# Clearing of the sorted-edge table in DRAM: whole-table zero fill replaced by a fill of the spare tail tiles plus indirect fills of each window's last tile

A Trainium2 kernel in raw Bass, reviewed for correctness before it was run.

## The reference

~~~python
import numpy as np
import jax
import jax.numpy as jnp
def _softmax(x, axis=-1):
    return jax.nn.softmax(x, axis=axis)
def _gelu(x):
    return jax.nn.gelu(x, approximate=True)
def _silu(x):
    return jax.nn.silu(x)
def _sigmoid(x):
    return jax.nn.sigmoid(x)
def _layernorm(x, axis=-1, eps=1e-05):
    m = jnp.mean(x, axis=axis, keepdims=True)
    v = jnp.var(x, axis=axis, keepdims=True)
    return (x - m) / jnp.sqrt(v + eps)
def _scatter_add(tgt, idx, src, axis=0):
    return tgt.at[idx].add(src)
def _segment_sum(src, seg, n):
    return jax.ops.segment_sum(src, seg, n)
kernel_name = 'mk_gnn_resnorm_d2_gnn_r32_40d893'
def setup_inputs(seed: int=0):
    np.random.seed(seed)
    _w = jnp.asarray
    def _rec_inputs():
        import jax
        import jax.numpy as jnp
        _gk = jax.random.key(seed)
        x = -0.0003713 + 1 * jax.random.normal(jax.random.fold_in(_gk, 1), (3125, 128), jnp.float32)
        src = jax.random.randint(jax.random.fold_in(_gk, 2), (100000,), 0, 3125, jnp.int32)
        dst = jnp.minimum((3125 * jax.random.uniform(jax.random.fold_in(_gk, 3), (100000,)) ** 2.0).astype(jnp.int32), 99999)
        _o = jnp.argsort(dst, stable=True)
        src = src[_o]
        dst = dst[_o]
        edge_attr_64 = -5.16925e-05 + 1.00005 * jax.random.normal(jax.random.fold_in(_gk, 11), (100000, 64), jnp.float32)
        edge_type_8 = jax.random.randint(jax.random.fold_in(_gk, 13), (100000,), 0, 8, jnp.int32)
        return (x, src, dst, edge_attr_64, edge_type_8)
    x, src, dst, edge_attr_64, edge_type_8 = _rec_inputs()
    def _L0_gnn_setup():
        import jax, jax.numpy as jnp
        import numpy as np
        N_NODES = 3125
        N_EDGES = 50000
        IN_CH = 128
        OUT_CH = 128
        EDGE_DIM = 64
        key = jax.random.key(seed)
        ks = jax.random.split(key, 7)
        x = jax.random.normal(ks[0], (N_NODES, IN_CH), dtype=jnp.float32)
        edge_index = jax.random.randint(ks[1], (2, N_EDGES), 0, N_NODES, dtype=jnp.int64)
        edge_attr = jax.random.normal(ks[2], (N_EDGES, EDGE_DIM), dtype=jnp.float32)
        lim1 = 1.0 / np.sqrt(IN_CH)
        W_lin = jax.random.uniform(ks[3], (IN_CH, OUT_CH), minval=-lim1, maxval=lim1, dtype=jnp.float32)
        b_lin = jax.random.uniform(ks[4], (OUT_CH,), minval=-lim1, maxval=lim1, dtype=jnp.float32)
        lim2 = 1.0 / np.sqrt(EDGE_DIM)
        W_edge = jax.random.uniform(ks[5], (EDGE_DIM, OUT_CH), minval=-lim2, maxval=lim2, dtype=jnp.float32)
        b_edge = jax.random.uniform(ks[6], (OUT_CH,), minval=-lim2, maxval=lim2, dtype=jnp.float32)
        return {'x': x, 'edge_index': edge_index, 'edge_attr': edge_attr, 'W_lin': W_lin, 'b_lin': b_lin, 'W_edge': W_edge, 'b_edge': b_edge}
    _L0_gnn_all = _L0_gnn_setup()
    _L0_gnn_in = {k: v for k, v in _L0_gnn_all.items() if k in ('W_lin', 'b_lin', 'W_edge', 'b_edge')}
    del _L0_gnn_all
    def _L1_gnn_setup():
        import jax, jax.numpy as jnp
        import numpy as np
        N = 3125
        E = 18750
        R = 8
        F = 128
        H = 128
        def rgcn_conv(x, src, dst, etype, W, root, bias):
            n, r = (x.shape[0], W.shape[0])
            msg = x[src]
            seg = dst * r + etype
            sums = jax.ops.segment_sum(msg, seg, num_segments=n * r)
            cnt = jax.ops.segment_sum(jnp.ones((src.shape[0],), dtype=x.dtype), seg, num_segments=n * r)
            h = (sums / jnp.maximum(cnt, 1.0)[:, None]).reshape(n, r, -1)
            return jnp.einsum('nrf,rfo->no', h, W) + x @ root + bias
        key = jax.random.key(seed)
        ks = jax.random.split(key, 12)
        s = 0.05
        x = jax.random.normal(ks[0], (N, F), dtype=jnp.float32)
        edge_index = jax.random.randint(ks[1], (2, E), 0, N, dtype=jnp.int64)
        edge_type = jnp.sort(jax.random.randint(ks[2], (E,), 0, R, dtype=jnp.int64))
        return {'x': x, 'edge_index': edge_index, 'edge_type': edge_type, 'W1': jax.random.normal(ks[3], (R, F, H), dtype=jnp.float32) * s, 'root1': jax.random.normal(ks[4], (F, H), dtype=jnp.float32) * s, 'b1': jax.random.normal(ks[5], (H,), dtype=jnp.float32) * s, 'W2': jax.random.normal(ks[6], (R, H, H), dtype=jnp.float32) * s, 'root2': jax.random.normal(ks[7], (H, H), dtype=jnp.float32) * s, 'b2': jax.random.normal(ks[8], (H,), dtype=jnp.float32) * s, 'W3': jax.random.normal(ks[9], (R, H, H), dtype=jnp.float32) * s, 'root3': jax.random.normal(ks[10], (H, H), dtype=jnp.float32) * s, 'b3': jax.random.normal(ks[11], (H,), dtype=jnp.float32) * s}
    _L1_gnn_all = _L1_gnn_setup()
    _L1_gnn_in = {k: v for k, v in _L1_gnn_all.items() if k in ('W1', 'root1', 'b1', 'W2', 'root2', 'b2', 'W3', 'root3', 'b3')}
    del _L1_gnn_all
    return {'x': x, 'src': src, 'dst': dst, 'edge_attr_64': edge_attr_64, 'edge_type_8': edge_type_8, 'L0_gnn_W_lin': _L0_gnn_in['W_lin'], 'L0_gnn_b_lin': _L0_gnn_in['b_lin'], 'L0_gnn_W_edge': _L0_gnn_in['W_edge'], 'L0_gnn_b_edge': _L0_gnn_in['b_edge'], 'L1_gnn_W1': _L1_gnn_in['W1'], 'L1_gnn_root1': _L1_gnn_in['root1'], 'L1_gnn_b1': _L1_gnn_in['b1'], 'L1_gnn_W2': _L1_gnn_in['W2'], 'L1_gnn_root2': _L1_gnn_in['root2'], 'L1_gnn_b2': _L1_gnn_in['b2'], 'L1_gnn_W3': _L1_gnn_in['W3'], 'L1_gnn_root3': _L1_gnn_in['root3'], 'L1_gnn_b3': _L1_gnn_in['b3']}
def reference(x, src, dst, edge_attr_64, edge_type_8, L0_gnn_W_lin, L0_gnn_b_lin, L0_gnn_W_edge, L0_gnn_b_edge, L1_gnn_W1, L1_gnn_root1, L1_gnn_b1, L1_gnn_W2, L1_gnn_root2, L1_gnn_b2, L1_gnn_W3, L1_gnn_root3, L1_gnn_b3):
    import jax
    import jax.numpy as jnp
    def _L0_gnn_ref(x, edge_index, edge_attr, W_lin, b_lin, W_edge, b_edge):
        import jax, jax.numpy as jnp
        import numpy as np
        N_NODES = 3125
        N_EDGES = 50000
        IN_CH = 128
        OUT_CH = 128
        EDGE_DIM = 64
        h = x @ W_lin + b_lin
        row, col = (edge_index[0], edge_index[1])
        x_j = h[col]
        msg = x_j + (edge_attr @ W_edge + b_edge)
        aggr = jax.ops.segment_sum(msg, row, num_segments=h.shape[0])
        return jax.nn.relu(aggr)
    def _L1_gnn_ref(x, edge_index, edge_type, W1, root1, b1, W2, root2, b2, W3, root3, b3):
        import jax, jax.numpy as jnp
        import numpy as np
        N = 3125
        E = 18750
        R = 8
        F = 128
        H = 128
        def rgcn_conv(x, src, dst, etype, W, root, bias):
            n, r = (x.shape[0], W.shape[0])
            msg = x[src]
            seg = dst * r + etype
            sums = jax.ops.segment_sum(msg, seg, num_segments=n * r)
            cnt = jax.ops.segment_sum(jnp.ones((src.shape[0],), dtype=x.dtype), seg, num_segments=n * r)
            h = (sums / jnp.maximum(cnt, 1.0)[:, None]).reshape(n, r, -1)
            return jnp.einsum('nrf,rfo->no', h, W) + x @ root + bias
        src, dst = (edge_index[0], edge_index[1])
        u = jax.nn.relu(rgcn_conv(x, src, dst, edge_type, W1, root1, b1))
        u = jax.nn.relu(rgcn_conv(u, src, dst, edge_type, W2, root2, b2))
        return rgcn_conv(u, src, dst, edge_type, W3, root3, b3)
    edge_index = jnp.stack([src, dst])
    x = _layernorm(x + _L0_gnn_ref(x, edge_index, edge_attr_64, L0_gnn_W_lin, L0_gnn_b_lin, L0_gnn_W_edge, L0_gnn_b_edge), axis=-1)
    x = _layernorm(x + _L1_gnn_ref(x, edge_index, edge_type_8, L1_gnn_W1, L1_gnn_root1, L1_gnn_b1, L1_gnn_W2, L1_gnn_root2, L1_gnn_b2, L1_gnn_W3, L1_gnn_root3, L1_gnn_b3), axis=-1)
    return x
_drawn_inputs = setup_inputs
def setup_inputs(seed=0):
    import zlib
    import numpy as np
    out = dict(_drawn_inputs(seed))
    spreads = {}
    factors = {}
    for name, (base, spread) in spreads.items():
        noise = np.random.default_rng([zlib.crc32(name.encode()), seed]).standard_normal(out[name].shape)
        drawn = base * np.exp(spread * noise) if base else spread * noise
        out[name] = jnp.asarray(drawn.astype(out[name].dtype))
    for name, factor in factors.items():
        out[name] = (out[name] * factor).astype(out[name].dtype)
    return out
~~~

## The kernel before

This version passed the check below.

Parts that the change does not touch are left out, as marked.

~~~python
from contextlib import ExitStack
import concourse.bass as bass
from concourse import mybir
F32 = mybir.dt.float32
F16 = mybir.dt.float16
I32 = mybir.dt.int32
ALU = mybir.AluOpType
ACT = mybir.ActivationFunctionType
AX = mybir.AxisListType
ET = mybir.EngineType
P = 128
D = 128
EA = 64
R = 8
EPS = 1e-5
CH = 8
CLAMPED = "a count of window starts at or before the tile, less one, cannot leave 0..NW-1"
def ds(start, size):
    return bass.ds(start, size)
def gnn_resnorm(nc, x, src, dst, edge_attr, edge_type, W_lin, b_lin, W_edge, b_edge, W1, root1, b1,
                W2, root2, b2, W3, root3, b3, out):
    N = x.shape[0]
    E = src.shape[0]
    NW = -(-N // P)
    LAST = N - (NW - 1) * P
    COLS = -(-E // (P * CH * 2)) * CH * 2
    FULL = E - (P - 1) * COLS
    EC = COLS // CH
    TC = -(-(E // P + NW) // CH)
    TILES = TC * CH
    HT = TILES // 2
    HC = COLS // 2
    SLOTS = TILES * P
    EA1 = EA + 1
    SUM = D + EA1
    META = 3
    PAY = EA + META
    FREE = 4095
    FREE_WIN = FREE >> 7
    CB = 11
    NB = 4
    LEAD = 14
    PACE = COLS * NB // (EC - LEAD) // NB * NB
    assert TC % NB == 1 and EC % 2 == 0 and (EC - LEAD) % NB == 0 and COLS % NB == 0 and NW % 2 == 1
    assert LEAD >= NB and FULL % CH == 0 and 0 < FULL
    assert FREE_WIN >= NW and COLS < 1 << CB and SLOTS >> CB < 64 and (N * R * P) >> CB < 1 << CB and (E + P - 1) < 1 << 24
    ctx = ExitStack()
    with ctx:
        def sb(name, shape, dt=F32):
            return ctx.enter_context(nc.sbuf_tensor(name, shape, dt))
        def sem(name):
            return ctx.enter_context(nc.semaphore(name))
        slot_rows = nc.dram_tensor("slot_rows", [SLOTS + COLS, PAY], F32).ap()
        y_table = [nc.dram_tensor(f"y_table{l}", [NW * P * R, D], F32).ap() for l in range(3)]
        slot_chunks = slot_rows[0:SLOTS, :].rearrange("(i k p) f -> i p k f", p=P, k=CH)
        y_rows = [y.rearrange("(n r) f -> n (r f)", r=R) for y in y_table]
        iota = sb("iota", [P, TILES])
        iota1 = sb("iota1", [P, P])
        iota_h = sb("iota_h", [P, TILES], F16)
        ones = sb("ones", [P, P])
        before = sb("before", [P, P])
        ident = sb("ident", [P, P])
        ident_h = sb("ident_h", [P, P], F16)
        half_h = sb("half_h", [P, P], F16)
        zeros = sb("zeros", [P, CH * PAY])
        eps = sb("eps", [P, 1])
        raw = sb("raw", [P, 3, COLS], I32)
        key = sb("key", [P, COLS], I32)
        key2 = sb("key2", [P, COLS], I32)
        win_h = sb("win_h", [P, COLS], F16)
        in_win = sb("in_win", [P, NW * COLS], F16)
        count_to = sb("count_to", [P, NW * COLS], F16)
        behind = sb("behind", [P, COLS])
        counts = sb("counts", [P, NW])
        tiles_i = sb("tiles_i", [P, NW], I32)
        base_i = sb("base_i", [P, NW], I32)
        tiles_f = sb("tiles_f", [P, NW])
        cum = sb("cum", [P, NW])
        start_tile = sb("start_tile", [P, 2, NW])
        base = sb("base", [P, NW])
        base_lo = sb("base_lo", [P, NW])
        base_hi = sb("base_hi", [P, NW])
        diag = sb("diag", [P, 2, 2, P], F16)
        start_col = sb("start_col", [NW, 1])
        started = sb("started", [NW, TILES])
        tile_win = sb("tile_win", [1, 2, TILES], I32)
        row_of = sb("row_of", [P, COLS], I32)
        meta = sb("meta", [P, COLS * META])
        pos_lo = sb("pos_lo", [P, COLS])
        pos_hi = sb("pos_hi", [P, COLS])
        code_lo = sb("code_lo", [P, COLS])
        code_hi = sb("code_hi", [P, COLS])
        dst_lo = sb("dst_lo", [P, COLS])
        dst_type = sb("dst_type", [P, COLS])
        ea_in = sb("ea_in", [P, 2, CH * EA])
        stage = sb("stage", [P, NB, CH * PAY])
        row_st = sb("row_st", [P, NB, CH], I32)
        slot_code = sb("slot_code", [P, TILES])
        slot_i = sb("slot_i", [P, TILES], I32)
        slot_k = sb("slot_k", [P, TILES], I32)
        slot_row = sb("slot_row", [P, TILES], I32)
        slot_used = sb("slot_used", [P, TILES])
        slot_lo = sb("slot_lo", [P, TILES])
        slot_type = sb("slot_type", [P, TILES])
        slot_w = sb("slot_w", [P, TILES])
        inv_cnt = sb("inv_cnt", [P, NW * R])
        sel_t = sb("sel_t", [P, CH * R])
        sel_tw = sb("sel_tw", [P, CH * R])
        w_sum = sb("w_sum", [P, CH])
        last_slots = sb("last_slots", [P, CH * (D + PAY)])
        idx_st = sb("idx_st", [P, NB, CH], I32)
        stats = sb("stats", [P, NW * 6])
        mv = sb("mv", [P, NW * 2])
# ... lines 114 to 119 left out
        CS = CH * (D + PAY)
# ... lines 121 to 123 left out
        h = late_a[:, 6144:6144 + NW * D]
        sort_h = late_a[:, 4096:4096 + NB * (4 * P + TILES + NW * R) // 2].bitcast(F16)
        cuts = [0]
        for width in (P, 2 * P, TILES, P, NW * R):
            cuts.append(cuts[-1] + NB * width)
        sel_lo, sel_lo_hi, sel_hi, sel_dst, sel_wt = (
            sort_h[:, a:z].rearrange("p (b m) -> p b m", b=NB) for a, z in zip(cuts, cuts[1:]))
        assert 4096 + (NB - 1) * CS <= 9344 and 4096 + cuts[-1] // 2 <= 9344
        sums = late_b[:, 0:NW * SUM]
        rooted = late_b[:, 0:NW * D]
        y_st = late_b[:, NW * D:NW * D + 2 * R * D].rearrange("p (b f) -> p b f", b=2)
        hT = late_b[:, NW * D + 2 * R * D:NW * D + 2 * R * D + 4 * P].rearrange("p (b f) -> p b f", b=2)
        nodes = late_b[:, 5760:5760 + NW * D]
        assert NW * D + 2 * R * D + 4 * P == 5760 and 5760 + NW * D <= NW * COLS // 2
        win_st = late_a[:, 9344:9344 + 2 * SUM].rearrange("p (b f) -> p b f", b=2)
        assert 6144 + NW * D == 9344 and 9344 + 2 * SUM <= NW * COLS // 2
        assert 2 * CH * P == 2048
        w_lin = sb("w_lin", [P, D])
        w_ea = sb("w_ea", [EA1, D])
        b_two = sb("b_two", [EA1, 2, D])
        WR = (R + 1) * D
        w_rel = [meta[:, 0:WR], meta[:, WR:2 * WR],
                 raw[:, :, :].rearrange("p a c -> p (a c)").bitcast(F32)[:, 0:WR]]
        bias = [sb(f"bias{l}", [P, D]) for l in range(3)]
        ps = ctx.enter_context(nc.psum_tensor("ps", [P, 8, 512], F32))
        ps_flat = ps[:, :, :].rearrange("p a b -> p (a b)")
        ACC = -(-NW * D // 512)
        TRN = [ps[:, 4 + half, 0:256].bitcast(F16) for half in range(2)]
        LOOK = ps[:, 6, 0:CH * R]
        assert ACC == 7 and 2 * SUM <= 512 and CH == 8
        names = ("tails_set iota_made zeros_made pool_const src_in dst_in type_in x_in w_in table_cleared "
                 "dve_step mask_made scan_made behind_made half_made rows_made counts_ready offsets_ready term_made term_added "
                 "start_turned started_made windows_made meta_made staged lo_picked codes_made "
                 "hi_picked sort_used slots_made slots_used idx_made sel_made picks_made turned "
                 "turned_copied pair_made tile_added looked looked_used w_step weighted "
                 "bias_made nodes_cleared chunk_begun n_staged h_staged n_turned n_copied n_made n_taken n_stat bn_step sd_made h_made h_turned "
                 "h_copied y_made y_taken_act y_taken_dve l_idx_made l_sel_made l_chunk_used "
                 "summed out_made out_in")
        S = {n: sem(n) for n in names.split()}
        ea_in_sem = [sem(f"ea_loaded{i}") for i in range(2)]
        scattered = [sem(f"scattered{i}") for i in range(NB)]
        slots_in = [sem(f"slots_in{i}") for i in range(NB)]
        gathered = [sem(f"gathered{i}") for i in range(NB)]
        l_gathered = [sem(f"l_gathered{i}") for i in range(2)]
        y_written = [sem(f"y_written{i}") for i in range(2)]
        NCONST = 8
        block = ctx.enter_context(nc.Block())
        def wait_used(eng, semaphore, value):
            if not (isinstance(value, int) and value == 0):
                eng.wait_ge(semaphore, value)
        def in_turns(eng, n, body, turns=2):
# ... lines 175 to 192 left out
        def _(sp):
            def edges(k, v, done):
                for p0, p1, n in ((0, 112, COLS), (112, 127, COLS), (127, 128, FULL)):
                    sp.dma_start(raw[p0:p1, k, 0:n],
                                 v[p0 * COLS:(p1 - 1) * COLS + n].rearrange("(p c) -> p c", c=n)
                                 ).then_inc(done, 16)
            sp.wait_ge(S["tails_set"], 1)
            edges(0, src, S["src_in"])
            edges(1, dst, S["dst_in"])
            edges(2, edge_type, S["type_in"])
            attr_by_col = bass.AP(tensor=edge_attr.tensor, offset=edge_attr.offset,
                                  ap=[[COLS * EA, P], [1, COLS * EA]])
            def load_attr(i, par, parts):
                sp.wait_ge(S["staged"], 3 * i + 3)
                for p0, p1 in parts:
                    sp.dma_start(ea_in[p0:p1, par, :], attr_by_col[p0:p1, ds(i * CH * EA, CH * EA)]
                                 ).then_inc(ea_in_sem[par], 32 // len(parts))
            for i in range(2):
                load_attr(i, i, ((0, P),))
            sp.wait_ge(S["zeros_made"], 1)
            sp.dma_start(slot_rows[0:SLOTS, :].rearrange("(p i) f -> p (i f)", p=P).rearrange(
                "p (i f) -> p i f", f=CH * PAY),
                zeros[:, :].unsqueeze(1).to_broadcast([P, TC, CH * PAY])).then_inc(S["table_cleared"], 16)
            with sp.Fori(1, FULL // CH // 2) as j:
                for par in range(2):
                    load_attr(2 * j + par, par, ((0, P),))
            with sp.Fori(FULL // CH // 2, EC // 2) as j:
                for par in range(2):
                    load_attr(2 * j + par, par, ((0, 112), (112, P - 1)))
            def load_x():
                sp.wait_ge(S["nodes_cleared"], 1)
                sp.dma_start(nodes[:, 0:(NW - 1) * D].rearrange("p (w f) -> p w f", f=D),
                             x[0:(NW - 1) * P, :].rearrange("(w p) f -> p w f", p=P)).then_inc(S["x_in"], 16)
                sp.dma_start(nodes[0:LAST, (NW - 1) * D:NW * D], x[(NW - 1) * P:N, :]).then_inc(S["x_in"], 16)
            def load_weights():
                sp.dma_start(w_lin[:, :], W_lin).then_inc(S["w_in"], 16)
                sp.dma_start(w_ea[0:EA, :], W_edge).then_inc(S["w_in"], 16)
                for i, b in enumerate((b_lin, b_edge)):
                    sp.dma_start(b_two[EA:EA1, i, :], b.rearrange("(a f) -> a f", a=1)).then_inc(S["w_in"], 16)
                for l, (W, root, b) in enumerate(((W1, root1, b1), (W2, root2, b2), (W3, root3, b3))):
                    sp.dma_start(w_rel[l][:, 0:R * D].rearrange("f (r o) -> f r o", r=R),
                                 W.rearrange("r f o -> f r o")).then_inc(S["w_in"], 16)
                    sp.dma_start(w_rel[l][:, R * D:(R + 1) * D], root).then_inc(S["w_in"], 16)
                    sp.dma_start(bias[l][:, :], b.rearrange("(a f) -> a f", a=1).to_broadcast([P, D])
                                 ).then_inc(S["w_in"], 16)
            load_x()
            for b in range(NB):
                sp.wait_ge(scattered[b], 16 * CH * -(-(EC - b) // NB))
            sp.wait_ge(S["sort_used"], COLS + NB)
            def load_slots(i, b, n):
                sp.wait_ge(S["slots_used"], i + 1)
                sp.dma_start(slots[b][:, :, D:D + PAY],
                             slot_chunks[ds(i, 1), :, :, :].squeeze(0)
                             ).then_inc(slots_in[b], 16)
                if isinstance(i, int) and i == NB - 1:
                    load_weights()
            in_turns(sp, TC, load_slots, NB)
            for l in range(3):
                def store_y(w, par, n):
# ... lines 252 to 259 left out
            sp.wait_ge(S["out_in"], 32)
        @block.gpsimd
        def _(pool):
            nc.gpsimd.memset(raw[:, :, FULL:COLS], FREE).then_inc(S["tails_set"], 1)
            nc.gpsimd.iota(iota[:, :], pattern=[[1, TILES]], base=0, channel_multiplier=0,
                           allow_small_or_imprecise_dtypes=True).then_inc(S["iota_made"], 1)
            nc.gpsimd.memset(zeros[:, :], 0.0).then_inc(S["zeros_made"], 1)
            nc.gpsimd.memset(ones[:, :], 1.0).then_inc(S["pool_const"], 1)
            nc.gpsimd.memset(meta[:, :], 1.0).then_inc(S["pool_const"], 1)
            nc.gpsimd.iota(iota_h[:, :], pattern=[[1, TILES]], base=0, channel_multiplier=0,
                           allow_small_or_imprecise_dtypes=True).then_inc(S["pool_const"], 1)
            nc.gpsimd.iota(iota1[:, :], pattern=[[1, P]], base=1, channel_multiplier=0,
                           allow_small_or_imprecise_dtypes=True).then_inc(S["pool_const"], 1)
            pool.wait_ge(S["pool_const"], 4)
            nc.gpsimd.affine_select(out=ident[:, :], in_=ones[:, :], compare_op=ALU.is_equal, fill=0.0, base=0,
                                    pattern=[[1, P]], channel_multiplier=-1).then_inc(S["pool_const"], 1)
            nc.gpsimd.affine_select(out=ident_h[:, :], in_=ones[:, :], compare_op=ALU.is_equal, fill=0.0,
                                    base=0, pattern=[[1, P]], channel_multiplier=-1
                                    ).then_inc(S["pool_const"], 1)
            nc.gpsimd.affine_select(out=before[:, :], in_=ones[:, :], compare_op=ALU.is_gt, fill=0.0, base=0,
                                    pattern=[[1, P]], channel_multiplier=-1).then_inc(S["pool_const"], 1)
            nc.gpsimd.memset(eps[:, :], EPS).then_inc(S["pool_const"], 1)
            pool.wait_ge(S["table_cleared"], 16)
            def scatter(i, b, n):
                pool.wait_ge(S["staged"], 3 * i + 9)
                pool.sem_inc(S["chunk_begun"], 1)
                for k in range(CH):
                    nc.gpsimd.indirect_dma_start(
                        out=slot_rows, out_offset=bass.IndirectOffsetOnAxis(ap=row_st[:, b, k:k + 1], axis=0),
                        in_=stage[:, b, PAY * k:PAY * (k + 1)], in_offset=None).then_inc(scattered[b], 16)
            in_turns(pool, EC, scatter, NB)
            def gather_x(i, b, n):
                pool.wait_ge(S["idx_made"], i + 1)
                pool.sem_inc(S["chunk_begun"], 1)
                for k in range(CH):
                    nc.gpsimd.indirect_dma_start(
                        out=slots[b][:, k, 0:D], out_offset=None, in_=x,
                        in_offset=bass.IndirectOffsetOnAxis(ap=idx_st[:, b, k:k + 1], axis=0)
                        ).then_inc(gathered[b], 16)
            in_turns(pool, TC, gather_x, NB)
            pool.wait_ge(S["tile_added"], TILES + CH)
            def stage_sums(w, par, n):
                pool.wait_ge(S["n_turned"], w + 1)
                nc.gpsimd.tensor_copy(win_st[:, par, :], sums[:, ds(w * SUM, SUM)]
                                      ).then_inc(S["n_staged"], 1)
            in_turns(pool, NW, stage_sums)
            for l in range(3):
                if l:
                    pool.wait_ge(S["h_made"], NW + ACC * l)
                def stage_h(w, par, n):
                    if l == 0:
                        pool.wait_ge(S["h_made"], w + 1)
                    pool.wait_ge(S["h_turned"], w + (l * NW + 1))
                    nc.gpsimd.tensor_copy(win_st[:, par, 0:D], (h if l else nodes)[:, ds(w * D, D)]
                                          ).then_inc(S["h_staged"], 1)
                in_turns(pool, NW, stage_h)
                pool.wait_ge(y_written[0], 16 * (NW // 2 + 1) * (l + 1))
                pool.wait_ge(y_written[1], 16 * (NW // 2) * (l + 1))
                def gather_y(i, par, n):
                    pool.wait_ge(S["l_idx_made"], i + (l * TC + 1))
                    pool.wait_ge(S["l_chunk_used"], i + (l * TC + 1))
                    pool.sem_inc(S["chunk_begun"], 1)
                    for k in range(CH):
                        nc.gpsimd.indirect_dma_start(
                            out=rows[:, par, k, :], out_offset=None, in_=y_table[l],
                            in_offset=bass.IndirectOffsetOnAxis(ap=idx_st[:, par, k:k + 1], axis=0)).then_inc(l_gathered[par], 16)
                in_turns(pool, TC, gather_y)
        @block.scalar
        def _(act):
# ... lines 329 to 332 left out
            def build_rows(i, par, loaded, b, n):
                act.wait_ge(ea_in_sem[par], 32 * loaded + 32)
                wait_used(act, scattered[b], 16 * CH * n)
                st = stage[:, b, :].rearrange("p (k f) -> p k f", f=PAY)
                copy(st[:, :, 0:EA], ea_in[:, par, :].rearrange("p (k f) -> p k f", f=EA)
                     ).then_inc(S["staged"], 1)
                if isinstance(i, int) and i == 0:
                    act.wait_ge(S["meta_made"], 1)
                copy(st[:, :, EA:PAY], meta[:, ds(i * CH * META, CH * META)].rearrange("p (k f) -> p k f", f=META)
                     ).then_inc(S["staged"], 1)
                if isinstance(i, int) and i == 0:
                    act.wait_ge(S["rows_made"], 1)
                copy(row_st[:, b, :], row_of[:, ds(i * CH, CH)]).then_inc(S["staged"], 1)
            def weigh_codes(c, b):
# ... lines 347 to 349 left out
                ins.then_inc(S["codes_made"], 1)
            act.wait_ge(S["pool_const"], NCONST)
            copy(half_h[:, :], ident[:, :], scale=0.5).then_inc(S["half_made"], 1)
            for i in range(LEAD):
                build_rows(i, i % 2, i // 2, i % NB, i // NB)
# ... lines 355 to 383 left out
            for l in range(3):
# ... lines 385 to 394 left out
                def edge_idx(i, par, n):
                    wait_used(act, l_gathered[par], 16 * CH * n + 16 * CH * l * (TC // 2 + 1 - par))
                    copy(idx_st[:, par, :], slot_row[:, ds(i * CH, CH)]).then_inc(S["l_idx_made"], 1)
                in_turns(act, TC, edge_idx)
            root_of_var(1)
        @block.tensor
        def _(pe):
# ... lines 402 to 406 left out
            def clear(banks):
                for b in banks:
                    nc.tensor.matmul(ps[:, b, :], zeros[:, 0:P], zeros[:, 0:512],
                                     start=True, stop=False, skip_group_check=True)
            def add(o, a, b):
                return nc.tensor.matmul(o, a, b, start=False, stop=False, skip_group_check=True)
            def whole(o, a, b):
                return nc.tensor.matmul(o, a, b, start=True, stop=True, skip_group_check=True)
            def windows(k, i):
# ... lines 416 to 418 left out
                return w
            pe.wait_ge(S["pool_const"], NCONST)
            pe.wait_ge(S["zeros_made"], 1)
            pe.wait_ge(S["half_made"], 1)
            zeros_h = zeros[:, 0:P // 2].bitcast(F16)
# ... lines 424 to 451 left out
            def sort_column(c, b, n):
                pe.wait_ge(S["codes_made"], c + 1)
                pe.wait_ge(S["hi_picked"], c + 1)
                for q in range(2):
                    for s in range(2):
                        add(ps[:, 2 * q + s, 0:HT], sel_lo_hi[:, b, q * P:(q + 1) * P],
                            sel_hi[:, b, s * HT:(s + 1) * HT])
                add(ps[:, 4, 0:NW * R], sel_dst[:, b, :], sel_wt[:, b, :]).then_inc(S["sort_used"], 1)
            in_turns(pe, COLS, sort_column, NB)
            pe.wait_ge(S["slots_made"], 1)
            def general(i, b, n):
# ... lines 463 to 487 left out
                pe.sem_inc(S["slots_used"], 1)
            in_turns(pe, TC, general, NB)
            pe.wait_ge(S["bias_made"], 1)
            pe.wait_ge(S["w_in"], 16 * 13)
            def turn_sums(w, par, n):
                pe.wait_ge(S["n_staged"], w + 1)
                nc.tensor.transpose(ps[:, par, 0:P], win_st[:, par, 0:D], ident[:, :])
                nc.tensor.transpose(ps[0:EA1, par, P:2 * P], win_st[:, par, D:SUM], ident[:, :]
                                    ).then_inc(S["n_turned"], 1)
            def node_sums(w, par, n):
# ... lines 498 to 503 left out
            for l in range(3):
                def turn_h(w, par, n):
                    pe.wait_ge(S["h_staged"], w + (l * NW + 1))
                    nc.tensor.transpose(ps[:, par, 0:P], win_st[:, par, 0:D], ident[:, :]
                                        ).then_inc(S["h_turned"], 1)
                def make_y(w, par, n):
# ... lines 510 to 521 left out
                def relational(i, par, n):
                    w = windows(1, i)
                    pe.wait_ge(S["l_sel_made"], i + (l * TC + 1))
                    pe.wait_ge(l_gathered[par], 16 * CH * n + 16 * CH * (l * (TC // 2 + 1 - par) + 1))
                    for k in range(CH):
                        m = add(ps_flat[:, ds(w[k] * D, D)], sel_f[:, par, k, :], rows[:, par, k, :])
                    m.then_inc(S["l_chunk_used"], 1)
                in_turns(pe, TC, relational)
        @block.vector
        def _(dve):
            dve.sem_inc(S["tile_added"], CH)
            dve.sem_inc(S["n_taken"], 2)
            dve.sem_inc(S["y_taken_dve"], 2)
            v = nc.vector
            steps = [0]
            def then(ins):
                ins.then_inc(S["dve_step"], 1)
                steps[0] += 1
                dve.wait_ge(S["dve_step"], steps[0])
            def bits(o, i, a, op, b=None, op2=None):
                then(v.tensor_scalar(o, i, a, b, op, op2) if op2 is not None else
                     v.tensor_scalar(o, i, a, None, op))
            def rank(k, index, slot, between=None):
                bits(key[:, :], index, 7, ALU.arith_shift_right)
                then(v.tensor_copy(win_h[:, :], key[:, :]))
                def mask(w):
                    v.tensor_scalar(in_win[:, ds(w * COLS, COLS)], win_h[:, :], iota[:, ds(w, 1)], None,
                                    ALU.is_equal).then_inc(S["mask_made"], 1)
                def scan(w):
                    at = ds(w * COLS, COLS)
                    dve.wait_ge(S["mask_made"], w + (k * NW + 1))
                    v.tensor_tensor_scan(count_to[:, at], in_win[:, at], in_win[:, at], 0.0, ALU.add, ALU.max
                                         ).then_inc(S["scan_made"], 1)
                mask(0)
                with dve.Fori(0, NW - 1) as w:
                    mask(w + 1)
                    scan(w)
                scan(NW - 1)
                dve.wait_ge(S["scan_made"], NW * (k + 1))
                v.tensor_copy(counts[:, :], count_to[:, :].rearrange("p (w c) -> p w c", c=COLS)[:, :, COLS - 1]
                              ).then_inc(S["counts_ready"], 1)
                if between is not None:
                    between()
                dve.wait_ge(S["offsets_ready"], k + 1)
                then(v.tensor_scalar(tiles_i[:, :], ps[:, 5, 256:256 + NW], float(P - 1), None, ALU.add))
                bits(tiles_i[:, :], tiles_i[:, :], 7, ALU.arith_shift_right)
                then(v.tensor_copy(tiles_f[:, :], tiles_i[:, :]))
                then(v.tensor_tensor_scan(cum[:, :], tiles_f[:, :], tiles_f[:, :], 0.0, ALU.add, ALU.max))
                then(v.tensor_tensor(start_tile[:, k, :], cum[:, :], tiles_f[:, :], ALU.subtract))
                then(v.scalar_tensor_tensor(base[:, :], start_tile[:, k, :], float(P), ps[:, 5, 0:NW],
                                            ALU.mult, ALU.add))
                then(v.tensor_copy(tiles_i[:, :], base[:, :]))
                bits(base_i[:, :], tiles_i[:, :], CB, ALU.arith_shift_right)
                then(v.tensor_scalar(base_hi[:, :], base_i[:, :], float(1 << CB - 1), None, ALU.mult))
                bits(base_i[:, :], tiles_i[:, :], (1 << CB) - 1, ALU.bitwise_and)
                then(v.tensor_scalar(base_lo[:, :], base_i[:, :], 0.5, None, ALU.mult))
                def term(w, par, n):
                    at = ds(w * COLS, COLS)
                    dve.wait_ge(S["term_added"], w + (k * NW + 1))
                    for part, of in enumerate((base_lo, base_hi)):
                        v.tensor_scalar(diag[:, par, part, :], ident_h[:, :], of[:, ds(w, 1)], None, ALU.mult)
                    v.tensor_tensor(count_to[:, at], count_to[:, at], in_win[:, at], ALU.mult
                                    ).then_inc(S["term_made"], 1)
                in_turns(dve, NW, term)
                dve.wait_ge(S["term_added"], NW * (k + 1) + 2)
                then(v.tensor_scalar(slot[:, :].rearrange("p (q c) -> p q c", q=2), ps[:, 6:8, 0:HC],
                                     2.0, -1.0, ALU.mult, ALU.add))
            def tile_windows(k):
                dve.wait_ge(S["start_turned"], k + 1)
                then(v.tensor_copy(start_col[:, :], ps[0:NW, 5, 0:1]))
                v.tensor_scalar(started[:, :], iota[0:NW, :], start_col[:, 0:1], None, ALU.is_ge
                                ).then_inc(S["started_made"], 1)
                dve.wait_ge(S["windows_made"], k + 1)
                then(v.tensor_scalar(tile_win[0:1, k, :].rearrange("p (q t) -> p q t", q=2),
                                     ps[0:1, 6:8, 0:HT], -1.0, None, ALU.add))
            def rest_of_rows():
                then(v.tensor_scalar(behind[:, :], raw[:, 0, :], float(FREE), 0.5, ALU.is_equal, ALU.mult))
                v.scalar_tensor_tensor(behind[:, :], iota[:, 0:COLS], float(SLOTS + 1), behind[:, :],
                                       ALU.add, ALU.mult).then_inc(S["behind_made"], 1)
                dve.wait_ge(S["pool_const"], NCONST)
                meta_v = meta[:, :].rearrange("p (c f) -> p c f", f=META)
                bits(key[:, :], raw[:, 0, :], P - 1, ALU.bitwise_and)
                then(v.tensor_scalar(meta_v[:, :, 1], key[:, :], 1.0, None, ALU.add))
                dve.wait_ge(S["dst_in"], 48)
                v.tensor_copy(meta_v[:, :, 2], raw[:, 1, :]).then_inc(S["meta_made"], 1)
            dve.wait_ge(S["iota_made"], 1)
            dve.wait_ge(S["src_in"], 48)
            rank(0, raw[:, 0, :], row_of, rest_of_rows)
            dve.sem_inc(S["rows_made"], 1)
            tile_windows(0)
            rank(1, raw[:, 1, :], key)
            bits(key2[:, :], key[:, :], P - 1, ALU.bitwise_and)
            then(v.tensor_copy(pos_lo[:, :], key2[:, :]))
            bits(key2[:, :], key[:, :], 7, ALU.arith_shift_right)
            then(v.tensor_copy(pos_hi[:, :], key2[:, :]))
            bits(key[:, :], raw[:, 1, :], P - 1, ALU.bitwise_and)
            then(v.tensor_copy(dst_lo[:, :], key[:, :]))
            dve.wait_ge(S["type_in"], 48)
            then(v.scalar_tensor_tensor(dst_type[:, :], win_h[:, :], float(R), raw[:, 2, :], ALU.mult, ALU.add))
            then(v.scalar_tensor_tensor(code_hi[:, :], raw[:, 0, :], float(R), raw[:, 2, :], ALU.mult, ALU.add))
            then(v.scalar_tensor_tensor(code_lo[:, :], code_hi[:, :], float(P), dst_lo[:, :], ALU.mult, ALU.add))
            then(v.tensor_scalar(key[:, :], code_lo[:, :], 1.0, None, ALU.add))
            bits(key2[:, :], key[:, :], CB, ALU.arith_shift_right)
            then(v.tensor_copy(code_hi[:, :], key2[:, :]))
# ... lines 626 to 630 left out
            def pick(o, n, scalar):
                return v.tensor_scalar(o, iota_h[:, 0:n], scalar, None, ALU.is_equal)
            def sort_picks(c, b, n):
                dve.wait_ge(S["sort_used"], c + 1)
                pick(sel_lo[:, b, :], P, pos_lo[:, ds(c, 1)]).then_inc(S["lo_picked"], 1)
                pick(sel_hi[:, b, :], TILES, pos_hi[:, ds(c, 1)])
                pick(sel_dst[:, b, :], P, dst_lo[:, ds(c, 1)])
                pick(sel_wt[:, b, :], NW * R, dst_type[:, ds(c, 1)]).then_inc(S["hi_picked"], 1)
# ... lines 639 to 641 left out
            then(v.tensor_copy(halves, ps[:, 2:4, 0:HT]))
            then(v.scalar_tensor_tensor(halves, ps[:, 0:2, 0:HT], float(1 << CB), halves, ALU.mult, ALU.add))
            then(v.tensor_scalar(slot_used[:, :], slot_code[:, :], 0.0, None, ALU.is_gt))
            then(v.tensor_scalar(slot_i[:, :], slot_code[:, :], -1.0, 0.0, ALU.add, ALU.max))
            bits(slot_k[:, :], slot_i[:, :], P - 1, ALU.bitwise_and)
            then(v.tensor_copy(slot_lo[:, :], slot_k[:, :]))
            bits(slot_row[:, :], slot_i[:, :], 7, ALU.arith_shift_right)
            bits(slot_k[:, :], slot_row[:, :], R - 1, ALU.bitwise_and)
            then(v.tensor_copy(slot_type[:, :], slot_k[:, :]))
            then(v.tensor_scalar(inv_cnt[:, :], ps[:, 4, 0:NW * R], 1.0, None, ALU.max))
            then(v.reciprocal(inv_cnt[:, :], inv_cnt[:, :]))
            dve.sem_inc(S["slots_made"], 1)
            def one_hots(i, b, n):
                par = b % 2
                dve.wait_ge(S["slots_used"], i + (NB - 1))
                for half in range(2):
                    at = slot_lo[:, ds(i * CH + 4 * half, 4)].unsqueeze(2).to_broadcast([P, 4, P])
                    m = v.tensor_tensor(sel_s[:, par, 4 * half:4 * half + 4, :],
                                        iota[:, 0:P].unsqueeze(1).to_broadcast([P, 4, P]), at, ALU.is_equal)
# ... lines 661 to 668 left out
            def take_chunk(i, b, n):
# ... lines 670 to 680 left out
                v.tensor_tensor(t, iota[:, 0:R].unsqueeze(1).to_broadcast([P, CH, R]),
                                slot_type[:, ds(i * CH, CH)].unsqueeze(2).to_broadcast([P, CH, R]),
                                ALU.is_equal).then_inc(S["w_step"], 1)
                dve.wait_ge(S["w_step"], 2 * i + 1)
                dve.wait_ge(S["looked"], 2 * i + 4)
                v.tensor_tensor(sel_tw[:, :], LOOK, sel_t[:, :], ALU.mult).then_inc(S["looked_used"], 1)
                dve.wait_ge(S["looked_used"], i + 1)
                wait_used(dve, S["weighted"], i)
# ... lines 689 to 693 left out
            in_turns_ahead(dve, TC, one_hots, take_chunk, NB)
            dve.wait_ge(S["w_in"], 16 * 13)
            v.tensor_tensor(w_ea[EA:EA1, :], b_two[EA:EA1, 0, :], b_two[EA:EA1, 1, :], ALU.add
                            ).then_inc(S["bias_made"], 1)
            dve.wait_ge(S["x_in"], 32)
            def add_node_sums(w, par, n):
                dve.wait_ge(S["n_made"], w + 3)
# ... lines 701 to 720 left out
            for l in range(3):
# ... lines 722 to 728 left out
                def weighted_one_hots(i, par, n):
                    dve.wait_ge(S["l_chunk_used"], i + (l * TC + 1))
                    for k in range(CH):
                        m = v.tensor_scalar(sel_f[:, par, k, :], iota[:, 0:P], slot_lo[:, ds(i * CH + k, 1)],
                                            slot_w[:, ds(i * CH + k, 1)], ALU.is_equal, ALU.mult)
                    m.then_inc(S["l_sel_made"], 1)
                in_turns(dve, TC, weighted_one_hots)
                dve.wait_ge(S["l_chunk_used"], TC * (l + 1) + 2)
                for b in range(ACC):
                    n = min(512, NW * D - 512 * b)
                    at = ds(512 * b, n)
                    v.tensor_tensor(h[:, at], ps[:, b, 0:n], rooted[:, at], ALU.add).then_inc(S["h_made"], 1)
            dve.wait_ge(S["h_made"], NW + 3 * ACC)
            then(v.tensor_tensor(h[:, :], h[:, :], nodes[:, :], ALU.add))
            for w in range(NW):
                v.bn_stats(stats[:, 6 * w:6 * w + 6], h[:, w * D:(w + 1) * D]).then_inc(S["n_stat"], 1)
            norm(h, 1, None).then_inc(S["out_made"], 1)
_INS = ["x", "src", "dst", "edge_attr_64", "edge_type_8", "L0_gnn_W_lin", "L0_gnn_b_lin", "L0_gnn_W_edge",
        "L0_gnn_b_edge", "L1_gnn_W1", "L1_gnn_root1", "L1_gnn_b1", "L1_gnn_W2", "L1_gnn_root2", "L1_gnn_b2",
        "L1_gnn_W3", "L1_gnn_root3", "L1_gnn_b3"]
def kernel(**inputs):
# ... lines 750 to 755 left out
    for name in _INS:
        a = _np.ascontiguousarray(inputs[name])
        arrays[f"in_{name}_dram"] = a
        args.append(nc.dram_tensor(f"in_{name}_dram", a.shape, _mybir.dt.from_np(a.dtype), kind="ExternalInput").ap())
    shape = inputs["x"].shape
    args.append(nc.dram_tensor("out_dram", shape, _mybir.dt.float32, kind="ExternalOutput").ap())
# ... lines 762 to 765 left out
~~~

## The change

The earlier version zeroed all 808 tiles of `slot_rows` before scattering edges into it, although nearly every row is overwritten. This version zeroes only rows that a scatter may leave untouched: the final `SPARE` tiles, with one plain DMA, and the last, partly filled tile of each source window, with eight indirect DMAs of 16-row blocks. The vector engine derives the tile numbers from the cumulative tile counts. An empty window is sent to a dump tile of its own behind the table, and padding edges move behind those dump tiles.

~~~diff
--- before.py
+++ after.py
@@ -33,25 +33,29 @@
     SLOTS = TILES * P
     EA1 = EA + 1
     SUM = D + EA1
     META = 3
+    ZB = 8
+    SPARE = TILES - (E + P - 1) // P
     PAY = EA + META
     FREE = 4095
     FREE_WIN = FREE >> 7
     CB = 11
     NB = 4
     LEAD = 14
     PACE = COLS * NB // (EC - LEAD) // NB * NB
     assert TC % NB == 1 and EC % 2 == 0 and (EC - LEAD) % NB == 0 and COLS % NB == 0 and NW % 2 == 1
+    assert 0 < SPARE and SPARE % 2 == 0 and SPARE // 2 <= P // ZB
     assert LEAD >= NB and FULL % CH == 0 and 0 < FULL
     assert FREE_WIN >= NW and COLS < 1 << CB and SLOTS >> CB < 64 and (N * R * P) >> CB < 1 << CB and (E + P - 1) < 1 << 24
     ctx = ExitStack()
     with ctx:
         def sb(name, shape, dt=F32):
             return ctx.enter_context(nc.sbuf_tensor(name, shape, dt))
         def sem(name):
             return ctx.enter_context(nc.semaphore(name))
-        slot_rows = nc.dram_tensor("slot_rows", [SLOTS + COLS, PAY], F32).ap()
+        slot_rows = nc.dram_tensor("slot_rows", [SLOTS + NW * P + COLS, PAY], F32).ap()
+        slot_blocks = slot_rows.rearrange("(b r) f -> b (r f)", r=P // ZB)
         y_table = [nc.dram_tensor(f"y_table{l}", [NW * P * R, D], F32).ap() for l in range(3)]
         slot_chunks = slot_rows[0:SLOTS, :].rearrange("(i k p) f -> i p k f", p=P, k=CH)
         y_rows = [y.rearrange("(n r) f -> n (r f)", r=R) for y in y_table]
         iota = sb("iota", [P, TILES])
@@ -61,9 +65,9 @@
         before = sb("before", [P, P])
         ident = sb("ident", [P, P])
         ident_h = sb("ident_h", [P, P], F16)
         half_h = sb("half_h", [P, P], F16)
-        zeros = sb("zeros", [P, CH * PAY])
+        zeros = sb("zeros", [P, P // ZB * PAY])
         eps = sb("eps", [P, 1])
         raw = sb("raw", [P, 3, COLS], I32)
         key = sb("key", [P, COLS], I32)
         key2 = sb("key2", [P, COLS], I32)
@@ -77,8 +81,12 @@
         tiles_f = sb("tiles_f", [P, NW])
         cum = sb("cum", [P, NW])
         start_tile = sb("start_tile", [P, 2, NW])
         base = sb("base", [P, NW])
+        empty = sb("empty", [P, NW])
+        last_tile = sb("last_tile", [P, NW])
+        to_clear = sb("to_clear", [P, 1])
+        clear_idx = sb("clear_idx", [P, ZB], I32)
         base_lo = sb("base_lo", [P, NW])
         base_hi = sb("base_hi", [P, NW])
         diag = sb("diag", [P, 2, 2, P], F16)
         start_col = sb("start_col", [NW, 1])
@@ -150,9 +158,9 @@
         ACC = -(-NW * D // 512)
         TRN = [ps[:, 4 + half, 0:256].bitcast(F16) for half in range(2)]
         LOOK = ps[:, 6, 0:CH * R]
         assert ACC == 7 and 2 * SUM <= 512 and CH == 8
-        names = ("tails_set iota_made zeros_made pool_const src_in dst_in type_in x_in w_in table_cleared "
+        names = ("tails_set iota_made zeros_made pool_const src_in dst_in type_in x_in w_in spare_cleared to_clear_made last_cleared "
                  "dve_step mask_made scan_made behind_made half_made rows_made counts_ready offsets_ready term_made term_added "
                  "start_turned started_made windows_made meta_made staged lo_picked codes_made "
                  "hi_picked sort_used slots_made slots_used idx_made sel_made picks_made turned "
                  "turned_copied pair_made tile_added looked looked_used w_step weighted "
@@ -209,11 +217,12 @@
                                  ).then_inc(ea_in_sem[par], 32 // len(parts))
             for i in range(2):
                 load_attr(i, i, ((0, P),))
             sp.wait_ge(S["zeros_made"], 1)
-            sp.dma_start(slot_rows[0:SLOTS, :].rearrange("(p i) f -> p (i f)", p=P).rearrange(
-                "p (i f) -> p i f", f=CH * PAY),
-                zeros[:, :].unsqueeze(1).to_broadcast([P, TC, CH * PAY])).then_inc(S["table_cleared"], 16)
+            sp.dma_start(slot_rows[SLOTS - SPARE * P:SLOTS, :].rearrange("(p i) f -> p (i f)", p=P).rearrange(
+                "p (i f) -> p i f", f=SPARE * PAY // 2),
+                zeros[:, 0:SPARE * PAY // 2].unsqueeze(1).to_broadcast([P, 2, SPARE * PAY // 2])
+                ).then_inc(S["spare_cleared"], 16)
             with sp.Fori(1, FULL // CH // 2) as j:
                 for par in range(2):
                     load_attr(2 * j + par, par, ((0, P),))
             with sp.Fori(FULL // CH // 2, EC // 2) as j:
@@ -278,9 +287,16 @@
                                     ).then_inc(S["pool_const"], 1)
             nc.gpsimd.affine_select(out=before[:, :], in_=ones[:, :], compare_op=ALU.is_gt, fill=0.0, base=0,
                                     pattern=[[1, P]], channel_multiplier=-1).then_inc(S["pool_const"], 1)
             nc.gpsimd.memset(eps[:, :], EPS).then_inc(S["pool_const"], 1)
-            pool.wait_ge(S["table_cleared"], 16)
+            pool.wait_ge(S["zeros_made"], 1)
+            pool.wait_ge(S["to_clear_made"], 1)
+            for k in range(ZB):
+                nc.gpsimd.indirect_dma_start(
+                    out=slot_blocks, out_offset=bass.IndirectOffsetOnAxis(ap=clear_idx[0:NW, k:k + 1], axis=0),
+                    in_=zeros[0:NW, :], in_offset=None).then_inc(S["last_cleared"], 16)
+            pool.wait_ge(S["last_cleared"], 16 * ZB)
+            pool.wait_ge(S["spare_cleared"], 16)
             def scatter(i, b, n):
                 pool.wait_ge(S["staged"], 3 * i + 9)
                 pool.sem_inc(S["chunk_begun"], 1)
                 for k in range(CH):
@@ -540,8 +556,19 @@
                 dve.wait_ge(S["dve_step"], steps[0])
             def bits(o, i, a, op, b=None, op2=None):
                 then(v.tensor_scalar(o, i, a, b, op, op2) if op2 is not None else
                      v.tensor_scalar(o, i, a, None, op))
+            def clear_last_tiles():
+                then(v.tensor_scalar(empty[:, :], tiles_f[:, :], 0.0, None, ALU.is_equal))
+                then(v.scalar_tensor_tensor(last_tile[:, :], iota[:, 0:NW], float(TILES + 1), cum[:, :],
+                                            ALU.add, ALU.subtract))
+                then(v.tensor_tensor(empty[:, :], empty[:, :], last_tile[:, :], ALU.mult))
+                then(v.scalar_tensor_tensor(last_tile[:, :], cum[:, :], -1.0, empty[:, :], ALU.add, ALU.add))
+                then(v.scalar_tensor_tensor(last_tile[:, :], last_tile[:, :], float(ZB), ident[:, 0:NW],
+                                            ALU.mult, ALU.mult))
+                then(v.tensor_reduce(to_clear[:, :], last_tile[:, :], AX.X, ALU.add))
+                v.tensor_scalar(clear_idx[:, :], iota[:, 0:ZB], to_clear[:, 0:1], None, ALU.add
+                                ).then_inc(S["to_clear_made"], 1)
             def rank(k, index, slot, between=None):
                 bits(key[:, :], index, 7, ALU.arith_shift_right)
                 then(v.tensor_copy(win_h[:, :], key[:, :]))
                 def mask(w):
@@ -569,8 +596,10 @@
                 then(v.tensor_tensor_scan(cum[:, :], tiles_f[:, :], tiles_f[:, :], 0.0, ALU.add, ALU.max))
                 then(v.tensor_tensor(start_tile[:, k, :], cum[:, :], tiles_f[:, :], ALU.subtract))
                 then(v.scalar_tensor_tensor(base[:, :], start_tile[:, k, :], float(P), ps[:, 5, 0:NW],
                                             ALU.mult, ALU.add))
+                if k == 0:
+                    clear_last_tiles()
                 then(v.tensor_copy(tiles_i[:, :], base[:, :]))
                 bits(base_i[:, :], tiles_i[:, :], CB, ALU.arith_shift_right)
                 then(v.tensor_scalar(base_hi[:, :], base_i[:, :], float(1 << CB - 1), None, ALU.mult))
                 bits(base_i[:, :], tiles_i[:, :], (1 << CB) - 1, ALU.bitwise_and)
@@ -595,9 +624,9 @@
                 then(v.tensor_scalar(tile_win[0:1, k, :].rearrange("p (q t) -> p q t", q=2),
                                      ps[0:1, 6:8, 0:HT], -1.0, None, ALU.add))
             def rest_of_rows():
                 then(v.tensor_scalar(behind[:, :], raw[:, 0, :], float(FREE), 0.5, ALU.is_equal, ALU.mult))
-                v.scalar_tensor_tensor(behind[:, :], iota[:, 0:COLS], float(SLOTS + 1), behind[:, :],
+                v.scalar_tensor_tensor(behind[:, :], iota[:, 0:COLS], float(SLOTS + NW * P + 1), behind[:, :],
                                        ALU.add, ALU.mult).then_inc(S["behind_made"], 1)
                 dve.wait_ge(S["pool_const"], NCONST)
                 meta_v = meta[:, :].rearrange("p (c f) -> p c f", f=META)
                 bits(key[:, :], raw[:, 0, :], P - 1, ALU.bitwise_and)
~~~

## The check

The check is the build for the chip, then a run in the instruction-level simulator with its race detector on. The run must end, and the outputs must be finite and agree with the reference within bounds. The ways it can end:

A. it passes
B. a data race: two accesses to the same memory (SBUF, PSUM or DRAM) that nothing orders, a PSUM bank conflict among them
C. a semaphore race: a wait that different increments can meet, or an increment or clear that is not ordered with a wait and can change what the wait sees
D. deadlock or hang: instructions wait on each other for ever, whether the build finds the cycle, the simulator stops, or the run times out
E. NaN or inf turns up in an output or on the way
F. wrong values: finite, but they differ from the reference by more than the check allows
G. a read of memory that was never written or still holds another tile's data, or an access out of bounds
H. the build refuses the kernel: no space, an operand or instruction that the hardware rules do not allow, or a check of the builder such as low-precision accumulation
I. the chip stops the program with an error

## The review, before the run

Sizes: N=3125, E=100000, NW=25, COLS=784, FULL=432, TC=101, TILES=808, SLOTS=103424, PAY=67. SPARE = 808 − 782 = 26, which is even, and 13 ≤ 16, so the new assert holds.

**Coverage.** Edges of a window fill consecutive slots from `start_tile*P`, so only its last tile can be partial. The tiles used number between 782 and 806. Everything from the used count upward therefore lies in tiles 782..807, which the spare fill covers. No row of `slot_rows[0:SLOTS]` stays unwritten.

**Shapes.** The table has 103424+3200+784 = 107408 rows, which is 6713 blocks of 16. A block is 1072 floats, the new width of `zeros`. The largest clear index is (808+24)·8+7 = 6663. The last padding row is 107407, in bounds. The spare fill is 3328 rows, viewed as [128, 2, 871], and 871 ≤ 1072.

**Index arithmetic.** A non-empty window gets `cum-1`. An empty one gets `cum-1 + (w+809-cum)` = 808+w. Multiplying by 8 and by `ident[:, 0:NW]`, then reducing, leaves window w's value on partition w. All values are small exact integers in fp32, converted to int32.

**Vector ordering.** Each dependent step goes through `then`, which waits for completion. `ident` is ready because `rest_of_rows`, called earlier in `rank(0)`, waits for `pool_const` at NCONST=8, and there are eight increments. `clear_idx` is written once, and Pool waits on `to_clear_made` before using it. `tiles_f` and `cum` are rewritten only in `rank(1)`, after these reads have completed.

**Counts.** `last_cleared` gets 8·16 = 128 and the wait is `16 * ZB`. `spare_cleared` gets 16 and the wait is 16. `to_clear_made` is 1 against 1. No other producer exists.

**Deadlock.** Pool now also waits on `rank(0)`, which needs `src_in`, `dst_in`, the constants and PE's offsets. None of these needs a scatter. Staging already needed `rows_made`, so no cycle appears.

**Clears against scatters and reads.** Pool waits for both clears before its first scatter. SP reads the table only after every `scattered[b]` count. Both are ordered.

**Padding.** Row 106624+c is unique per column and clear of the dump tiles. Its half, about 53,700 at most, stays in the same fp32 binade as before.

**SBUF.** The growth is about 2.4 KB per partition. The visible tensors total roughly 200 KiB of about 208 KiB, which is tight but probably fits.

**Least trusted: the two clears against each other.** SP issues the spare fill right after `sp.wait_ge(S["zeros_made"], 1)`. It writes tiles 782..807. Pool issues the eight indirect fills after only `zeros_made` and `to_clear_made`. The line `pool.wait_ge(S["spare_cleared"], 16)` comes after those fills and after the wait on `last_cleared`.

Do the destinations overlap? The source is uniform, so 24 windows hold about 4096 edges each and the last about 1696. Average slack is about 64 slots per window, so about 794 tiles are used. Window 24 then spans roughly tiles 780..793. Its last tile, about 793, is inside the spare range. Only a used count of exactly 782 would avoid the overlap.

Does anything order them? The spare DMA's completion increments only `spare_cleared`, and no engine waits on it before the indirect fills. The vector chain leading to `to_clear_made` waits on `src_in` and `dst_in`, which belong to earlier DMAs. The Trainium skill's DMA page says nothing orders DMAs across engines except a wait on the completion semaphore. Both writers store zero, so the values would be right, but this is an unordered write-write pair on the same DRAM bytes.

The remaining doubt is whether the detector follows indirect destinations. The kernel gives every padding edge and every empty window its own dump row or tile, which suggests that overlapping indirect writes matter. If indirect writes are exempt, the version should pass.

A: 35%
B: 54%
C: 1%
D: 2%
E: 1%
F: 2%
G: 2%
H: 2%
I: 1%

Forecast: B.

## The result

The version failed with a data race.

~~~text
RaceCondition: Single-core race (core 0)
WRITE(slot_rows) without proper synchronization with prior op WRITE(slot_rows) that updates spare_cleared to 16, but this WRITE only waited on spare_cleared >= 0. Both are SDMA packets (numbered per (queue, engine) ring, over the whole run, in the order their producers registered them): prior is packets on HWDGE queue of SP (qSPDynamicHW) engines 0,1,2,3,4,5,6,7,8,9,10,11,12,13,14,15 (#11 on engine 0); current is packet #0 on SWDGE queue 0 (qPoolDynamic) engine 4: different DMA queues, and nothing but a waited semaphore orders packets across queues. Remedy: wait the earlier DMA's semaphore bef [cut]
Prior Instruction I-67 :  SP DMACopy wait:S[zeros_made]>=1 out=[dt.float32@slot_rows_set+6706432:[[871, 256], [1, 1], [1, 871]]] in=[dt.float32@zeros_set:[[1072, 128], [0, 2], [1, 871]]] queue=qSPDynamicHW mode=Copy oob_is_err=True cce_op=AluOpType.bypass single_packet=False ant_dge_precooked=False  update:S[spare_cleared]+=16
Current Instruction I-368 :  PL DMACopy out=[dt.float32@slot_rows_set:[[1072, 6713], [1, 1072]]] in=[dt.float32@zeros_set:[[1072, 25], [1, 1072]], dt.int32@clear_idx_set:[[8, 25], [1, 1]], R[Pool_last_index_366]] queue=qPoolDynamic mode=Copy oob_is_err=True cce_op=AluOpType.bypass single_packet=False ant_dge_precooked=False  update:S[last_cleared]+=16
~~~

## The repair

A later version passed the same check. Against the failing version:

~~~diff
--- before.py
+++ after.py
@@ -283,25 +283,25 @@
             nc.gpsimd.affine_select(out=ident[:, :], in_=ones[:, :], compare_op=ALU.is_equal, fill=0.0, base=0,
                                     pattern=[[1, P]], channel_multiplier=-1).then_inc(S["pool_const"], 1)
             nc.gpsimd.affine_select(out=ident_h[:, :], in_=ones[:, :], compare_op=ALU.is_equal, fill=0.0,
                                     base=0, pattern=[[1, P]], channel_multiplier=-1
                                     ).then_inc(S["pool_const"], 1)
             nc.gpsimd.affine_select(out=before[:, :], in_=ones[:, :], compare_op=ALU.is_gt, fill=0.0, base=0,
                                     pattern=[[1, P]], channel_multiplier=-1).then_inc(S["pool_const"], 1)
             nc.gpsimd.memset(eps[:, :], EPS).then_inc(S["pool_const"], 1)
             pool.wait_ge(S["zeros_made"], 1)
+            pool.wait_ge(S["spare_cleared"], 16)
             pool.wait_ge(S["to_clear_made"], 1)
             for k in range(ZB):
                 nc.gpsimd.indirect_dma_start(
                     out=slot_blocks, out_offset=bass.IndirectOffsetOnAxis(ap=clear_idx[0:NW, k:k + 1], axis=0),
                     in_=zeros[0:NW, :], in_offset=None).then_inc(S["last_cleared"], 16)
             pool.wait_ge(S["last_cleared"], 16 * ZB)
-            pool.wait_ge(S["spare_cleared"], 16)
             def scatter(i, b, n):
                 pool.wait_ge(S["staged"], 3 * i + 9)
                 pool.sem_inc(S["chunk_begun"], 1)
                 for k in range(CH):
                     nc.gpsimd.indirect_dma_start(
                         out=slot_rows, out_offset=bass.IndirectOffsetOnAxis(ap=row_st[:, b, k:k + 1], axis=0),
                         in_=stage[:, b, PAY * k:PAY * (k + 1)], in_offset=None).then_inc(scattered[b], 16)
             in_turns(pool, EC, scatter, NB)
             def gather_x(i, b, n):
~~~

## Which parts matter

Each of these was run through the same check:

- only the part of the repair at lines 292 to 292 (from `pool.wait_ge(S["to_clear_made"], 1)`) of the failing version: passed the check
- only the part of the repair at lines 298 to 298 (from `pool.wait_ge(S["spare_cleared"], 16)`) of the failing version: failed with a data race, as before

## Why

The change splits the clearing of `slot_rows` between two issuers. SP fills the spare tail with one plain DMA that increments `spare_cleared`. Pool fills each window's last tile with eight indirect DMAs that increment `last_cleared`. Some of their destination bytes are the same unless the windows use exactly 782 tiles, and nothing orders the one against the other.

**SP's range.** The plain fill starts at row `SLOTS - SPARE * P` = 103424 − 3328 = 100096. That is float 100096·67 = 6706432, the offset printed for I-67. It covers tiles 782 to 807.

**Pool's range.** A non-empty window sends blocks `(cum-1)*8 + k`, which are the eight 16-row blocks of its last tile. The windows together use U tiles, and 100000 edges need at least 782. The last non-empty window's last tile is U−1, so it lies inside 782..807 unless U is exactly 782. Uniform sources put U near 794, so an overlap is to be expected. The exact U is not shown.

**Order of events in code.**
- SP waits for `zeros_made`, issues the fill and goes on with its attribute loads.
- Pool waits for `zeros_made` and `to_clear_made`, then issues the eight clears.
- Only afterwards does Pool reach `pool.wait_ge(S["last_cleared"], 16 * ZB)` and then `pool.wait_ge(S["spare_cleared"], 16)`.
- The vector work behind `to_clear_made` waits on `src_in` and `dst_in`. Those are DMAs that SP issued before the spare fill, so their completion says nothing about the spare fill.

When a clear is issued, Pool has therefore waited for nothing of the spare fill. This is the tool's "only waited on spare_cleared >= 0". The two writes sit on different queues (`qSPDynamicHW` and `qPoolDynamic`), so no ring order links them either. I-368 prints `clear_idx_set` without an offset, which fits the first trip, k = 0.

**The repair.** It adds `pool.wait_ge(S["spare_cleared"], 16)` before the loop of clears and drops the same line after it. The added wait alone passed the check. Dropping the later line alone failed as before. The added wait is thus the whole cure. It holds back every clear until the full count of 16, when the fill's data has landed, so it orders the writes rather than hiding them. The dropped line is only redundant: once the earlier wait has passed, it is already met.

**Not settled.** The printed output pattern of I-368 names the whole table, so the message does not prove that the tool compared actual rows. The engine number would fit that reading under two assumptions. The DMA page of the Trainium skill takes the largest k up to 16 that divides the slowest dimension of both sides; if both sides count as the 25 rows moved, and not the printed 6713, k is 5. If the first share also went to engine 0, engine 4 holds partitions 20 to 24, among them window 24. Whether a draw with U = 782 would pass is not run. Giving the two fills disjoint tiles instead is not run either.

## On a chip

By the code, a wrong result on a chip is not expected: both writers copy the same `zeros`, and the failing version still waits for both counts before the first scatter, so the overlapping bytes end as zero in either order. The missing order itself is real, since the Trainium skill's page "DMA: Bandwidth & Descriptors" says that only a waited completion semaphore orders DMAs. No chip run is shown.

## The review in hindsight

The review was right, and it named both the place and the mechanism. The deciding step was to ask whether the two clears overlap and then work it out with numbers: tiles 782..807 for the plain fill, about 794 tiles used, hence window 24's last tile inside the spare range. The second step was to search for an order between them. It found that `pool.wait_ge(S["spare_cleared"], 16)` stands after the indirect fills, and that the DMA counts the vector chain waits on are `src_in` and `dst_in`, not `spare_cleared`. Noting that equal values do not make the pair ordered kept it from dismissing the overlap as harmless.

It left A at 35% over the question "whether the detector follows indirect destinations". Its argument from the dump rows for padding edges and empty windows could not settle that. In the kernel before, the scatters waited for `table_cleared`, so that version's pass did not test a plain fill against an unordered indirect write. The caution was fair, and it is no flaw in the reading of the code.

## What to carry to other kernels

When one fill is split into several DMAs, whichever queues they are issued on, compute each one's destination range and look for overlap, data-dependent indices included. Where ranges can meet, an order between the two, such as the wait on the first DMA's full completion count, must stand before the second is issued; a wait placed after both protects later users only. Two writers of the same value still count as a race for this check.
